# A change to a kernel

A Trainium2 kernel in raw Bass. Each change is traced through the code before it is run; then its result is given, and at the end why.

## The inputs

From the reference program:

~~~python
kernel_name = 'mk_adaln_d1_jaxref_r8_9a4510'
~~~

The reference program's inputs, by name, type and shape:

~~~text
L0_attn_x: float32 [8, 512, 128]
L0_attn_norm_w: float32 [128]
L0_attn_Wq: float32 [64, 128]
L0_attn_Wk: float32 [64, 128]
L0_attn_Wv: float32 [64, 128]
L0_attn_wi_w: float32 [1, 128]
L0_attn_wi_b: float32 [1]
L0_attn_wf_w: float32 [1, 128]
L0_attn_wf_b: float32 [1]
L0_attn_Wo: float32 [64, 128]
L0_attn_bo: float32 [64]
L0_attn_Wout: float32 [128, 64]
L0_ffn_Wr: float32 [128, 8]
L0_ffn_br: float32 [8]
L0_ffn_W1: float32 [8, 128, 256]
L0_ffn_b1: float32 [8, 256]
L0_ffn_W2: float32 [8, 256, 128]
L0_ffn_b2: float32 [8, 128]
L0_c: float32 [8, 128]
L0_wmod: float32 [128, 768]
~~~

## The kernel

This version passes the check below. Parts that the changes do not touch are left out, as marked.

~~~python
import concourse.bass as bass
from concourse import mybir
from contextlib import ExitStack
def adaln_mlstm_moe_kernel(
    nc: bass.Bass,
    x_in: bass.AP,
    norm_w: bass.AP,
    Wq: bass.AP,
    Wk: bass.AP,
    Wv: bass.AP,
    wi_w: bass.AP,
    wi_b: bass.AP,
    wf_w: bass.AP,
    wf_b: bass.AP,
    Wo: bass.AP,
    bo: bass.AP,
    Wout: bass.AP,
    Wr: bass.AP,
    br: bass.AP,
    W1: bass.AP,
    b1: bass.AP,
    W2: bass.AP,
# ... lines 23 to 26 left out
):
# ... lines 28 to 30 left out
    ALU = mybir.AluOpType
    ACT = mybir.ActivationFunctionType
    P = 128
    B, T, D = x_in.shape
    DH = Wq.shape[0]
    E = Wr.shape[1]
    FF = W1.shape[2]
    NT = T // P
    NU = FF // P
    N = E * NU
    LAG = 3
    NMOD = wmod.shape[1] // D
    LN_EPS, RMS_EPS = 1e-5, 1e-6
    SCALE = float(DH) ** -0.5
    FAR = 1e30
    NZ = DH + 2
    NVO = NZ + DH
    NS = DH + 1
    LO, LO2 = 32, 64
    GK = P
    R_C, R_B1, R_WI, R_WF, R_NORM, R_END = 0, B, B + E * NU, B + E * NU + 1, B + E * NU + 2, B + E * NU + 3
    WIDTH = [T - P * j for j in range(NT)]
    START = [sum(WIDTH[:j]) for j in range(NT)]
    NW = sum(WIDTH)
    CONSTS = 8 + E
    POOL_STEPS = (1, 8, 9, 10, 11, 12, 13, 14, 15)
    BEFORE_LAST_STEPS = (1, 8, 12, 13, 15)
    LAST_STEPS = (1, 4, 6, 8, 10, 12)
    WIDE_FILL = {8: 1, 9: 1, 10: 1, 11: 1, 12: 1, 13: 2}
    CHUNKS = ((0, 1), (1, 2), (2, 4), (4, E))
    ctx = ExitStack()
    with ctx:
        def sb(name, shape, dt=fp32):
            return ctx.enter_context(nc.sbuf_tensor(name, shape, dt))
        def sem(name):
            return ctx.enter_context(nc.semaphore(name))
        ident = sb("ident", [P, P])
        ones = sb("ones", [P, P])
        warm = sb("warm", [P, P])
        tri = sb("tri", [P, P])
        far = sb("far", [P, P])
        mean_col = sb("mean_col", [P, 1])
        neg_row = sb("neg_row", [1, T])
        iota_e = sb("iota_e", [P, E])
        minus_half = sb("minus_half", [P, NT])
        mask_e = sb("mask_e", [P, N, E])
        small_rows = sb("small_rows", [R_END, D])
        qk_raw = sb("qk_raw", [2 * DH, D])
        vo_raw = sb("vo_raw", [2 * DH, D])
        wout_raw = sb("wout_raw", [D, DH])
        wmod_sb = sb("wmod_sb", [D, NMOD * D])
        w1_raw = sb("w1_raw", [D, E, FF])
        w2_raw = sb("w2_raw", [P, E, NU, D])
        b2_raw = sb("b2_raw", [GK, D])
        wr_sb = sb("wr_sb", [D, E])
        zb_bc = sb("zb_bc", [P, 2])
        bo_bc = sb("bo_bc", [P, DH])
        br_bc = sb("br_bc", [P, E])
        cols = sb("cols", [P, R_END])
        silu_c = sb("silu_c", [P, B])
        tanh_c = sb("tanh_c", [P, B])
        mods = sb("mods", [P, NMOD, B])
        sign_g = sb("sign_g", [P, 2, B])
        mag_g = sb("mag_g", [P, 2, B])
        wqk = sb("wqk", [D, 2 * DH])
        wvzo = sb("wvzo", [D, NVO])
        woutT = sb("woutT", [DH, D])
        diag_ga = sb("diag_ga", [P, B, D])
        wout_ga = sb("wout_ga", [DH, B, D])
        w1_hi = sb("w1_hi", [D, E, FF], fp32r)
        w1_lo = sb("w1_lo", [D, E, FF], fp32r)
        w2_hi = sb("w2_hi", [P, E, NU, D], fp32r)
        w2_lo = sb("w2_lo", [P, E, NU, D], fp32r)
        neg_b1 = sb("neg_b1", [P, N])
        b1_sel = sb("b1_sel", [P, N, LO2 + E])
        b2_parts3 = sb("b2_parts3", [GK, D], fp32r)
        x_all = sb("x_all", [P, B * T])
        h2_hi = sb("h2_hi", [D, 2 * T], fp32r)
        h2_lo = sb("h2_lo", [D, 2 * T], fp32r)
        gate_rows = sb("gate_rows", [LO2 + E, T])
        gateT = sb("gateT", [GK, 2 * T], fp32r)
        gate_bc = [sb(f"gate_bc{k}", [P, E, T]) for k in range(2)]
        gates_d = nc.dram_tensor("gates_d", [B, E * T], fp32).ap()
        stats = [sb(f"stats{k}", [P, NT, 6]) for k in range(2)]
        mv = [sb(f"mv{k}", [P, NT, 2]) for k in range(2)]
        var_eps = [sb(f"var_eps{k}", [P, NT]) for k in range(2)]
        rstd = [sb(f"rstd{k}", [P, NT]) for k in range(2)]
        xn = [sb(f"xn{k}", [P, NT, D]) for k in range(2)]
        hT = sb("hT", [D, T])
        h_ga = sb("h_ga", [D, T])
        sq = sb("sq", [D, T])
        ms_eps = sb("ms_eps", [P, NT])
        rms = sb("rms", [P, NT])
        rms2 = sb("rms2", [P, NT])
        rms_inv = sb("rms_inv", [P, NT])
        kk = sb("kk", [2 * DH, T], fp32r)
        qq = sb("qq", [2 * DH, T], fp32r)
        qz = sb("qz", [2 * DH, T], fp32r)
        zg = sb("zg", [P, NT, 2])
        zp = sb("zp", [P, NT - 1])
        vs = sb("vs", [P, NT, NS])
        zo = sb("zo", [P, NT, DH])
        th = sb("th", [P, NT, DH])
        a_col = sb("a_col", [P, NT])
        m_row = sb("m_row", [1, T])
        mb = sb("mb", [P, NT, P])
        ew = sb("ew", [P, NW])
        den = sb("den", [P, NT])
        rden = sb("rden", [P, NT])
        uh = sb("uh", [P, NT, DH])
        hh = sb("hh", [P, NT, DH])
        hhT = sb("hhT", [DH, T])
        h2T = sb("h2T", [D, T])
        lg = sb("lg", [P, NT, E])
        mx = sb("mx", [P, NT, 8])
        ix = sb("ix", [P, NT, 8], u32)
        top_d = sb("top_d", [P, NT])
        top_e2 = sb("top_e2", [P, NT])
        top_s = sb("top_s", [P, NT])
        top_g = sb("top_g", [P, 2, NT])
        gate_a = sb("gate_a", [P, NT, E])
        gate_b = sb("gate_b", [P, NT, E])
        gates = sb("gates", [P, NT, LO2 + LO])
        hg = [sb(f"hg{k}", [P, T]) for k in range(4)]
        hg_hi = [sb(f"hg_hi{k}", [P, T], fp32r) for k in range(4)]
        hg_lo = [sb(f"hg_lo{k}", [P, T], fp32r) for k in range(4)]
        y_sb = sb("y_sb", [D, T])
        bank = [ctx.enter_context(nc.psum_tensor(f"bank{k}", [P, 512], fp32)) for k in range(8)]
        up_bank, b2_bank = bank[0:4], bank[4]
        bA, bB, bC = bank[5], bank[6], bank[7]
        s_small = sem("s_small")
# ... lines 162 to 209 left out
        s_kqlo = sem("s_kqlo")
        s_qz = sem("s_qz")
        s_ms = sem("s_ms")
        s_mse = sem("s_mse")
        s_rms = sem("s_rms")
        s_rms2 = sem("s_rms2")
        s_vz = sem("s_vz")
        s_z = sem("s_z")
        s_zp = sem("s_zp")
        s_v = sem("s_v")
        s_zo = sem("s_zo")
        s_th = sem("s_th")
        s_F = sem("s_F")
        s_a = sem("s_a")
        s_aT = sem("s_aT")
        s_M = sem("s_M")
        s_Mb = sem("s_Mb")
        s_mask = sem("s_mask")
        s_E = sem("s_E")
        s_S = sem("s_S")
        s_P = sem("s_P")
        s_pv = sem("s_pv")
        s_den = sem("s_den")
        s_rd = sem("s_rd")
        s_hh = sem("s_hh")
        s_hhT = sem("s_hhT")
        s_hhc = sem("s_hhc")
        s_x1p = sem("s_x1p")
        s_x1 = sem("s_x1")
        s_x2T = sem("s_x2T")
        s_h2 = sem("s_h2")
        s_h2hi = sem("s_h2hi")
        s_h2lo = sem("s_h2lo")
        s_lgp = sem("s_lgp")
        s_lg = sem("s_lg")
        s_mx = sem("s_mx")
        s_ix = sem("s_ix")
        s_td = sem("s_td")
        s_te = sem("s_te")
        s_ts = sem("s_ts")
        s_g1 = sem("s_g1")
        s_g2 = sem("s_g2")
        s_gab2 = sem("s_gab2")
        s_gates = sem("s_gates")
        s_gT = sem("s_gT")
        s_grow = sem("s_grow")
        s_gfirstT = sem("s_gfirstT")
        s_gfirst = sem("s_gfirst")
        s_gst = sem("s_gst")
        s_gbc = [sem(f"s_gbc{k}") for k in range(len(CHUNKS))]
        s_ghi = sem("s_ghi")
        s_glo = sem("s_glo")
        s_up = sem("s_up")
        s_hg = sem("s_hg")
        s_hghi = sem("s_hghi")
        s_lo_dve = sem("s_lo_dve")
        s_lo_pool = sem("s_lo_pool")
        s_dn = sem("s_dn")
        s_ysb = sem("s_ysb")
        s_yT = sem("s_yT")
        s_o = sem("s_o")
        s_out = sem("s_out")
        def vzo(j, start, stop):
            o = j % 2 * NVO
            return (bA, bB)[j // 2][:, o + start:o + stop]
        def gate_bank(start):
            return bank[3] if start else bB
        def y_banks(b):
            return ((bB, 0, T // 2), (bA, T // 2, T)) if b == B - 1 else ((bank[4], 0, T),)
        FIRST_GATE_BANK = {0: bank[4], B - 1: bA}
        block = ctx.enter_context(nc.Block())
        x_v = x_in.rearrange("b (j p) d -> b p j d", p=P)
        out_v = out.rearrange("b (j p) d -> b p j d", p=P)
        def row(ap, b):
            return ap[:, bass.ds(b * T, T)]
        def row2(ap, b):
            return ap[:, b % 2 * T:(b % 2 + 1) * T]
        def bcast(ap, n):
            return ap.unsqueeze(2).to_broadcast([ap.shape[0], ap.shape[1], n])
        def wait_apart(eng, of, value):
            eng.wait_ge(of, value)
        def pool_steps(b):
            return LAST_STEPS if b == B - 1 else BEFORE_LAST_STEPS if b == B - 2 else POOL_STEPS
        def los(b, n, by_pool):
            whole = sum(1 for r in range(b) for m in range(N) if (m in pool_steps(r)) == by_pool)
            return whole + sum(1 for m in range(n + 1) if (m in pool_steps(b)) == by_pool)
        def last_turns(body):
            body(B - 3, True, True, False, lambda n: True)
            body(B - 2, True, False, False, lambda n: True)
            body(B - 1, False, False, False, lambda n: n < N)
        @block.sync
        def _(sp):
            def load_x(b, n, of):
                sp.dma_start(x_all[:, b * T:(b + n) * T].rearrange("p (j d) -> p j d", j=n * NT),
                             x_v[b:b + n].rearrange("b p j d -> p b j d").rearrange("p b j d -> p (b j) d")).then_inc(of, 16)
            sp.dma_start(small_rows[R_C:R_C + B, :], c_in).then_inc(s_small, 16)
            sp.dma_start(small_rows[R_B1:R_WI, :], b1.rearrange("e (u f) -> (e u) f", f=P)).then_inc(s_small, 16)
            sp.dma_start(small_rows[R_WI:R_WF, :], wi_w).then_inc(s_small, 16)
            load_x(0, 1, s_x0)
            sp.dma_start(wout_raw[:, :], Wout).then_inc(s_wqko, 16)
            sp.dma_start(wmod_sb[:, :], wmod).then_inc(s_wmod, 16)
            load_x(1, 1, s_x_row1)
            sp.dma_start(wr_sb[:, :], Wr).then_inc(s_bc, 16)
            sp.dma_start(zb_bc[:, 0:1], wi_b.partition_broadcast(P)).then_inc(s_bc, 16)
            sp.dma_start(zb_bc[:, 1:2], wf_b.partition_broadcast(P)).then_inc(s_bc, 16)
            sp.dma_start(bo_bc[:, :], bo.partition_broadcast(P)).then_inc(s_bc, 16)
            sp.dma_start(br_bc[:, :], br.partition_broadcast(P)).then_inc(s_bc, 16)
            sp.dma_start(w1_raw[:, :, :], W1.rearrange("e h f -> h e f")).then_inc(s_w1, 16)
            sp.dma_start(w2_raw[:, :, :, :].rearrange("f e u h -> f (e u) h"),
                         W2.rearrange("e (u f) h -> f (e u) h", f=P)).then_inc(s_w2, 16)
            sp.dma_start(b2_raw[0:E, :], b2).then_inc(s_b2, 16)
            sp.dma_start(b2_raw[LO:LO + E, :], b2).then_inc(s_b2, 16)
            sp.dma_start(b2_raw[LO2:LO2 + E, :], b2).then_inc(s_b2, 16)
            load_x(2, B - 2, s_x_rest)
            def gates_out(b):
                sp.wait_ge(s_grow, b + 1)
                sp.dma_start(gates_d[b].rearrange("(e t) -> e t", e=E), gate_rows[0:E, :]).then_inc(s_gst, 16)
                if b >= 2:
                    sp.wait_ge(s_hg, (b - 1) * N)
                sp.wait_ge(s_gst, 16 * (b + 1))
                for k, (lo, hi) in enumerate(CHUNKS):
                    if k == 0 and b in FIRST_GATE_BANK:
                        continue
                    sp.dma_start(gate_bc[b % 2][:, lo:hi, :].rearrange("p e t -> p (e t)"),
                                 gates_d[b, lo * T:hi * T].partition_broadcast(P)).then_inc(s_gbc[k], 16)
            gates_out(0)
            for b in range(B):
                if b + 1 < B:
                    gates_out(b + 1)
                halves = y_banks(b)
                for k, (bank_, c0, c1) in enumerate(halves):
                    sp.wait_ge(s_o, b + 1 + k)
                    sp.dma_start(out_v[b, :, c0 // P:c1 // P, :],
                                 row(x_all, b)[:, c0:c1].rearrange("p (j d) -> p j d", d=D)).then_inc(s_out, 16)
            sp.wait_ge(s_out, 16 * (B + 1))
        @block.gpsimd
        def _(pool):
            g = nc.gpsimd
            pool.dma_start(vo_raw[0:DH, :], Wv).then_inc(s_wvo, 16)
            pool.dma_start(vo_raw[DH:2 * DH, :], Wo).then_inc(s_wvo, 16)
            g.memset(ident[:, :], 0.0).then_inc(s_pool, 1)
            g.memset(tri[:, :], 1.0).then_inc(s_pool, 1)
            g.memset(far[:, :], 0.0).then_inc(s_pool, 1)
            g.memset(minus_half[:, :], -0.5).then_inc(s_const, 1)
            g.memset(qz[0:DH, :].bitcast(fp32), 0.0).then_inc(s_const, 1)
            pool.wait_ge(s_pool, 3)
            g.affine_select(out=ident[:, :], in_=ident[:, :], compare_op=ALU.not_equal, fill=1.0, base=0,
                            pattern=[[-1, P]], channel_multiplier=1).then_inc(s_const, 1)
            g.memset(ones[:, :], 1.0).then_inc(s_const, 1)
            g.memset(mean_col[:, :], 1.0 / D).then_inc(s_const, 1)
            g.memset(neg_row[:, :], -3e38).then_inc(s_const, 1)
            for e in range(E):
                g.memset(iota_e[:, e:e + 1], float(e)).then_inc(s_const, 1)
            g.affine_select(out=tri[:, :], in_=tri[:, :], compare_op=ALU.is_ge, fill=0.0, base=0,
                            pattern=[[1, P]], channel_multiplier=-1).then_inc(s_const, 1)
            g.affine_select(out=far[:, :], in_=far[:, :], compare_op=ALU.is_ge, fill=FAR, base=0,
                            pattern=[[1, P]], channel_multiplier=-1).then_inc(s_const, 1)
            pool.wait_ge(s_const, CONSTS)
            def norm(k, b, first=False):
                wait_apart(pool, s_mv[k], b + 1)
                g.tensor_scalar(var_eps[k][:, :], mv[k][:, :, 1], LN_EPS, None, ALU.add).then_inc(s_ve[k], 1)
                if k == 0 and not first:
                    wait_apart(pool, s_xT, b)
                g.tensor_tensor(xn[k][:, :, :], row(x_all, b).rearrange("p (j d) -> p j d", j=NT),
                                bcast(mv[k][:, :, 0], D), ALU.subtract).then_inc(s_xc[k], 1)
                pool.wait_ge(s_ve[k], b + 1)
                g.tensor_tensor(rstd[k][:, :], var_eps[k][:, :], minus_half[:, :], ALU.pow).then_inc(s_rs[k], 1)
                pool.wait_ge(s_xc[k], b + 1)
                wait_apart(pool, s_rs[k], b + 1)
                g.tensor_tensor(xn[k][:, :, :], xn[k][:, :, :], bcast(rstd[k][:, :], D), ALU.mult).then_inc(s_xn[k], 1)
            def body(b, end, start, ahead, live, opening=False):
                m1, m2 = b + 1, b + 2
                for t in range(LAG, N + LAG):
                    if t == 7 and end:
                        norm(1, m1)
                    if t == 8 and start:
                        pool.wait_ge(s_mse, m2 + 1)
                        g.tensor_tensor(rms[:, :], ms_eps[:, :], minus_half[:, :], ALU.pow).then_inc(s_rms, 1)
                    if t == (11 if opening else 9 if b == -2 else 5) and ahead:
                        norm(0, b + 3)
                    if t == 10 and end:
# ... lines 391 to 401 left out
            g.affine_select(out=mask_e[:, :, :], in_=mask_e[:, :, :], compare_op=ALU.not_equal, fill=1.0, base=0,
                            pattern=[[1, E], [0, NU], [-1, E]], channel_multiplier=0).then_inc(s_mask0, 1)
            body(-2, False, True, True, lambda n: False)
            body(-1, True, True, True, lambda n: n >= N, opening=True)
# ... lines 406 to 409 left out
        def _(act):
            a = nc.scalar
            act.dma_start(small_rows[R_WF:R_NORM, :], wf_w).then_inc(s_small, 16)
            act.dma_start(small_rows[R_NORM:R_END, :], norm_w.rearrange("(a n) -> a n", a=1)).then_inc(s_small, 16)
            act.dma_start(qk_raw[0:DH, :], Wq).then_inc(s_wqko, 16)
            act.dma_start(qk_raw[DH:2 * DH, :], Wk).then_inc(s_wqko, 16)
            act.wait_ge(s_cols, 1)
            a.activation(tanh_c[:, :], cols[:, R_C:R_C + B], ACT.Tanh, scale=0.5).then_inc(s_tanhc, 1)
            act.wait_ge(s_mods, 1)
            def weights(p, j):
                last = a.activation(ew[:, START[j]:START[j] + P], mb[:, j, :], ACT.Exp, bias=a_col[:, j:j + 1], scale=-1.0)
                if j < NT - 1:
                    last = a.activation(ew[:, START[j] + P:START[j] + WIDTH[j]], bB[:, P * (j + 1):T],
                                        ACT.Exp, bias=a_col[:, j:j + 1], scale=-1.0)
                last.then_inc(s_E, 1)
            def body(b, end, start, ahead, live, weights_hi=False, opening=False):
                m1, m2 = b + 1, b + 2
                for t in range(LAG, N + LAG):
                    if t == 10 and end:
                        a.activation(row2(h2_hi, m1), bC[:, :], ACT.Identity, bias=mods[:, 3, bass.ds(m1, 1)],
                                     scale=mods[:, 4, bass.ds(m1, 1)]).then_inc(s_h2hi, 1)
                    if t == 7 and start:
                        act.wait_ge(s_qk, m2 + 1)
                        a.activation(kk[DH:2 * DH, :], bB[DH:2 * DH, :], ACT.Copy)
                        a.activation(qq[0:DH, :], bB[0:DH, :], ACT.Copy).then_inc(s_qkT, 1)
                        act.wait_ge(s_qkT, m2 + 1)
                        a.activation(qz[DH:2 * DH, :], qq[0:DH, :], ACT.Copy).then_inc(s_qz, 1)
                    if live(t - 1):
                        k = (t - 1) % 4
                        act.wait_ge(s_hg, b * N + t)
                        a.activation(hg_hi[k][:, :], hg[k][:, :], ACT.Copy).then_inc(s_hghi, 1)
                    if t == N and (opening or b == B - 2):
                        act.wait_ge(s_gfirstT, sorted(FIRST_GATE_BANK).index(m1) + 1)
                        a.activation(gate_bc[m1 % 2][:, 0, :], FIRST_GATE_BANK[m1][:, :], ACT.Copy).then_inc(s_gfirst, 1)
                    if weights_hi and t == 7:
                        act.wait_ge(s_w1, 16)
                        a.activation(w1_hi[:, :, :], w1_raw[:, :, :], ACT.Copy).then_inc(s_whi, 1)
                        act.wait_ge(s_w2, 16)
                        a.activation(w2_hi[:, :, :, :], w2_raw[:, :, :, :], ACT.Copy).then_inc(s_whi, 1)
                    if t == 4 and end:
                        act.wait_ge(s_hhT, m1 + 1)
                        a.activation(hhT[:, :], bB[0:DH, :], ACT.Copy).then_inc(s_hhc, 1)
                    if t == 5 and start:
                        act.wait_ge(s_xT, m2 + 1)
                        a.activation(hT[:, :], bA[:, :], ACT.Identity, bias=mods[:, 0, bass.ds(m2, 1)],
                                     scale=mods[:, 1, bass.ds(m2, 1)]).then_inc(s_hT, 1)
                    if t == 6 and start:
                        a.activation(sq[:, :], bA[:, :], ACT.Square, bias=mods[:, 0, bass.ds(m2, 1)],
                                     scale=mods[:, 1, bass.ds(m2, 1)]).then_inc(s_sq, 1)
                    if t == 8 and start:
                        if m2 == 0:
                            act.wait_ge(s_dve0, 3)
                        a.activation(h_ga[:, :], hT[:, :], ACT.Copy, scale=mods[:, 2, bass.ds(m2, 1)]).then_inc(s_hga, 1)
                    if t == 9 and end:
                        act.wait_ge(s_x2T, m1 + 1)
                        a.activation(h2T[:, :], bC[:, :], ACT.Identity, bias=mods[:, 3, bass.ds(m1, 1)],
                                     scale=mods[:, 4, bass.ds(m1, 1)]).then_inc(s_h2, 1)
                    if t == 10 and start:
                        act.wait_ge(s_zo, m2 + 1)
                        a.activation(th[:, :, :], zo[:, :, :], ACT.Tanh, scale=0.5).then_inc(s_th, 1)
                    if t == 12 and end:
                        act.wait_ge(s_td, m1 + 1)
                        a.activation(top_e2[:, :], top_d[:, :], ACT.Exp).then_inc(s_te, 1)
                    if t == (N - 2 if start else N - 3) and end:
                        act.wait_ge(s_gT, m1 + 1)
                        if m1 >= 1:
                            act.wait_ge(s_gst, 16 * m1)
                            act.wait_ge(s_glo, m1)
                        a.activation(gate_rows[:, :], gate_bank(start)[0:LO2 + E, :], ACT.Copy).then_inc(s_grow, 1)
                    if start and t in (14, 15, 16):
                        if t == 14:
                            act.wait_ge(s_mask, m2 + 1)
                        if t == 16:
                            weights(m2, 3)
                        weights(m2, t - 14)
                    if t == (N if opening else N - 1) and end:
                        act.wait_ge(s_grow, m1 + 1)
                        a.activation(row2(gateT, m1)[0:LO2 + E, :], gate_rows[:, :], ACT.Copy).then_inc(s_ghi, 1)
                if live(N - 1):
                    for k, (y, c0, c1) in enumerate(y_banks(b)):
                        act.wait_ge(s_dn, b * N + N + k)
                        a.activation(y_sb[:, c0:c1], y[:, c0:c1], ACT.Copy, scale=mods[:, 5, bass.ds(b, 1)]).then_inc(s_ysb, 1)
            body(-2, False, True, True, lambda n: False, weights_hi=True)
            body(-1, True, True, True, lambda n: n >= N, opening=True)
            for b in range(B - 3):
                body(b, True, True, True, lambda n: True)
            last_turns(body)
        @block.vector
        def _(dve):
            v = nc.vector
            def norm_stats(k, b):
                for j in range(NT):
                    last = v.bn_stats(stats[k][:, j, :], x_all[:, bass.ds(b * T + j * P, P)])
                last.then_inc(s_st[k], 1)
            def norm_aggr(k, b):
                wait_apart(dve, s_st[k], b + 1)
                for j in range(NT):
                    last = v.bn_aggr(mv[k][:, j, :], stats[k][:, j, :])
                last.then_inc(s_mv[k], 1)
            v.memset(warm[:, :], 0.0).then_inc(s_warm, 1)
            v.memset(gates[:, :, :], 0.0).then_inc(s_gz, 1)
            v.memset(gateT[:, :].bitcast(fp32), 0.0).then_inc(s_zero, 1)
            dve.wait_ge(s_colsT, 1)
            v.tensor_copy(cols[:, :], bank[0][:, 0:R_END]).then_inc(s_cols, 1)
            dve.wait_ge(s_tanhc, 1)
            v.scalar_tensor_tensor(silu_c[:, :], tanh_c[:, :], 1.0, cols[:, R_C:R_C + B], ALU.add, ALU.mult).then_inc(s_silu, 1)
            dve.wait_ge(s_x0, 16)
            norm_stats(0, 0)
            norm_aggr(0, 0)
            dve.wait_ge(s_wT, 1)
            nw = cols[:, R_NORM:R_NORM + 1]
            v.tensor_scalar(wqk[:, :], bank[1][:, 0:2 * DH], nw, SCALE, ALU.mult, ALU.mult)
            v.tensor_scalar(wvzo[:, 0:DH], bank[2][:, 0:DH], nw, None, ALU.mult)
            v.tensor_scalar(wvzo[:, DH:NZ], cols[:, R_WI:R_WF + 1], nw, None, ALU.mult)
            v.tensor_scalar(wvzo[:, NZ:NVO], bank[2][:, DH:2 * DH], nw, None, ALU.mult)
# ... lines 525 to 530 left out
            last.then_inc(s_mods, 1)
            for n, m in enumerate((2, 5)):
                v.tensor_scalar(sign_g[:, n, :], md[:, m, :], 0.0, 1.0, ALU.is_ge, ALU.mult)
                v.tensor_scalar(mods[:, m, :], md[:, m, :], 0.5, 0.25, ALU.mult, ALU.max)
# ... lines 535 to 544 left out
            def row_diag():
                dve.wait_ge(s_dve0, 3)
                v.tensor_tensor(diag_ga[:, :, :], ident[:, :].unsqueeze(1).to_broadcast([P, B, D]),
                                bcast(mods[:, 2, :], D), ALU.mult).then_inc(s_diag, 1)
            def row_weights():
                dve.wait_ge(s_gab, 2)
                for n in range(2):
                    v.scalar_tensor_tensor(wout_ga[:, 4 * n:4 * n + 4, :],
                                           bank[n][0:DH, :].rearrange("p (b d) -> p b d", b=4), 0.5,
                                           woutT[:, :].unsqueeze(1).to_broadcast([DH, 4, D]),
                                           ALU.mult, ALU.mult).then_inc(s_wga, 1)
            def b1_parts():
                dve.wait_ge(s_mask0, 3)
                v.tensor_scalar(neg_b1[:, :], cols[:, R_B1:R_WI], -1.0, None, ALU.mult)
                for o in (0, LO, LO2):
                    last = v.tensor_tensor(b1_sel[:, :, o:o + E], mask_e[:, :, :], bcast(cols[:, R_B1:R_WI], E), ALU.mult)
                last.then_inc(s_b1, 1)
            def b2_sums():
                dve.wait_ge(s_b2w, 1)
                dve.wait_ge(s_b2, 48)
                for o in (0, LO, LO2):
                    last = v.tensor_tensor(b2_raw[o:o + E, :], b2_raw[o:o + E, :], b2_bank[o:o + E, 0:D], ALU.add)
                last.then_inc(s_b2s, 1)
            def b2_split():
                v.memset(b2_parts3[:, :].bitcast(fp32), 0.0).then_inc(s_b2z, 1)
                dve.wait_ge(s_b2z, 1)
                dve.wait_ge(s_b2s, 1)
                for o in (0, LO, LO2):
                    last = v.tensor_copy(b2_parts3[o:o + E, :], b2_raw[o:o + E, :])
                last.then_inc(s_b2h, 1)
                dve.wait_ge(s_b2h, 1)
                v.tensor_tensor(b2_parts3[LO2:LO2 + E, :], b2_raw[LO2:LO2 + E, :], b2_parts3[LO2:LO2 + E, :].bitcast(fp32),
                                ALU.subtract).then_inc(s_b2l, 1)
            def weights_lo(n, q):
                raw, hi, lo = ((w1_raw, w1_hi, w1_lo), (w2_raw, w2_hi, w2_lo))[n]
                dve.wait_ge(s_whi, n + 1)
                v.tensor_tensor(lo[:, 2 * q:2 * q + 2], raw[:, 2 * q:2 * q + 2], hi[:, 2 * q:2 * q + 2].bitcast(fp32),
                                ALU.subtract).then_inc(s_wlo, 1)
            def scores_times_weights(m, j):
                src = (bC[:, 0:T], bA[:, 0:WIDTH[1]], bC[:, 0:WIDTH[2]], bA[:, WIDTH[1]:T])[j]
                dve.wait_ge(s_E, m * NT + (1, 2, 4, 3)[j])
                dve.wait_ge(s_S, m * NT + (1, 3, 4, 3)[j])
                w = ew[:, START[j]:START[j] + WIDTH[j]]
                v.tensor_tensor(w, w, src, ALU.mult).then_inc(s_P, 1)
            def out_rows(b):
                for k, (y, c0, c1) in enumerate(y_banks(b)):
                    dve.wait_ge(s_yT, b + 1 + k)
                    x_row = row(x_all, b)[:, c0:c1]
                    src = bank[4] if k else bC
                    v.tensor_tensor(x_row, x_row, src[:, 0:c1 - c0], ALU.add).then_inc(s_o, 1)
            def body(b, end, start, ahead, live, first=False, opening=False):
                m1, m2 = b + 1, b + 2
                def middle(t):
                    if end:
# ... lines 599 to 604 left out
                        if t == 11:
                            dve.wait_ge(s_lgp, m1 + 1)
                            v.tensor_tensor(lg[:, :, :], bC[:, 0:NT * E].rearrange("p (j e) -> p j e", j=NT),
                                            br_bc[:, :].unsqueeze(1).to_broadcast([P, NT, E]), ALU.add).then_inc(s_lg, 1)
                        if t == 12:
                            dve.wait_ge(s_mx, m1 + 1)
# ... lines 611 to 614 left out
                        if t == 13:
                            dve.wait_ge(s_te, m1 + 1)
                            v.tensor_scalar(top_s[:, :], top_e2[:, :], 1.0, None, ALU.add).then_inc(s_ts, 1)
                            dve.wait_ge(s_ix, m1 + 1)
                            v.tensor_tensor(gate_a[:, :, :], iota_b, ix[:, :, 0:1].to_broadcast([P, NT, E]), ALU.is_equal)
                            v.tensor_tensor(gate_b[:, :, :], iota_b, ix[:, :, 1:2].to_broadcast([P, NT, E]), ALU.is_equal)
                    if start:
                        if t == 7:
# ... lines 623 to 632 left out
                def after(t):
                    if end:
# ... lines 635 to 637 left out
                        if t == 5:
                            dve.wait_ge(s_x1p, m1 + 1)
                            v.tensor_tensor(row(x_all, m1), row(x_all, m1), bC[:, :], ALU.add).then_inc(s_x1, 1)
                        if t == (6 if start else 5):
                            if not start:
                                wait_apart(dve, s_x1, m1 + 1)
# ... lines 644 to 653 left out
                    if end and t == 13:
# ... lines 655 to 659 left out
                        dve.wait_ge(s_gab2, m1 + 1)
                        v.tensor_tensor(gates3, gate_a[:, :, :].unsqueeze(2).to_broadcast([P, NT, 3, E]),
                                        gate_b[:, :, :].unsqueeze(2).to_broadcast([P, NT, 3, E]), ALU.add).then_inc(s_gates, 1)
                    if start:
                        if t == 7:
# ... lines 665 to 668 left out
                            for j in range(NT):
                                last = v.scalar_tensor_tensor(zo[:, j, :], vzo(j, NZ, NVO), rms[:, j:j + 1],
                                                              bo_bc[:, :], ALU.mult, ALU.add)
                            last.then_inc(s_zo, 1)
                            dve.wait_ge(s_vz, m2 + 1)
                            for j in range(NT):
                                last = v.scalar_tensor_tensor(zg[:, j, :], vzo(j, DH, NZ), rms[:, j:j + 1],
                                                              zb_bc[:, :], ALU.mult, ALU.add)
                            last.then_inc(s_z, 1)
                            wait_apart(dve, s_z, m2 + 1)
                            v.tensor_tensor_scan(zp[:, :], ones[:, 0:NT - 1], zg[:, 0:NT - 1, 1], 0.0, ALU.mult, ALU.add).then_inc(s_zp, 1)
                            dve.wait_ge(s_rms2, m2 + 1)
                            for h in range(2):
                                last = v.tensor_tensor(vs[:, 2 * h:2 * h + 2, 0:DH], vz[h][:, :, 0:DH],
                                                       bcast(rms2[:, 2 * h:2 * h + 2], DH), ALU.mult)
                            last.then_inc(s_v, 1)
                        if t == 11:
                            dve.wait_ge(s_F, m2 + 1)
                            v.tensor_tensor(a_col[:, :], zg[:, :, 0], bA[:, F0:F0 + NT], ALU.subtract).then_inc(s_a, 1)
                        if t == (13 if opening else 12):
                            dve.wait_ge(s_aT, m2 + 1)
                            v.tensor_tensor_scan(m_row[0:1, :], bA[0:1, :], neg_row[0:1, :], -3e38, ALU.max, ALU.max).then_inc(s_M, 1)
                        if t == 13:
                            dve.wait_ge(s_Mb, m2 + 1)
                            v.tensor_tensor(mb[:, :, :], bB[:, :].rearrange("p (j t) -> p j t", j=NT),
                                            far[:, :].unsqueeze(1).to_broadcast([P, NT, P]), ALU.add).then_inc(s_mask, 1)
                        if t in (14, 15):
                            scores_times_weights(m2, t - 14)
                        if t == 16 and not opening:
                            scores_times_weights(m2, 3)
                            scores_times_weights(m2, 2)
                    if ahead and t == 4:
                        dve.wait_ge(s_xn[0], b + 3)
                        norm_aggr(0, b + 3)
                for t in range(LAG, N + LAG):
                    if b == B - 1 and t == LAG + 1:
                        out_rows(b - 1)
                    if opening and t == N:
                        scores_times_weights(m2, 3)
                        scores_times_weights(m2, 2)
                    if live(t):
                        n, k = t % N, t % 4
                        own = b if t < N else b + 1
                        if n < NU and own in FIRST_GATE_BANK:
                            dve.wait_ge(s_gfirst, sorted(FIRST_GATE_BANK).index(own) + 1)
                        elif n == 0:
                            dve.wait_ge(s_gbc[0], 16 * own)
                        elif n in [NU * lo for lo, hi in CHUNKS]:
                            dve.wait_ge(s_gbc[[NU * lo for lo, hi in CHUNKS].index(n)], 16 * (own + 1))
                        dve.wait_ge(s_up, b * N + (t + 1))
                        v.scalar_tensor_tensor(hg[k][:, :], up_bank[n % 4][:, :], neg_b1[:, n:n + 1],
                                               gate_bc[own % 2][:, n // NU, :], ALU.max, ALU.mult).then_inc(s_hg, 1)
                    if t == N + 1 and end:
                        dve.wait_ge(s_ghi, m1 + 1)
                        v.tensor_tensor(row2(gateT, m1)[LO:LO + E, :], gate_rows[LO:LO + E, :],
                                        row2(gateT, m1)[LO:LO + E, :].bitcast(fp32), ALU.subtract).then_inc(s_glo, 1)
                    if start or t not in (12, 13):
                        middle(t)
                    if live(t - 1) and (t - 1) % N not in pool_steps(b):
                        k = (t - 1) % 4
                        dve.wait_ge(s_hghi, b * N + t)
                        v.tensor_tensor(hg_lo[k][:, :], hg[k][:, :], hg_hi[k][:, :].bitcast(fp32), ALU.subtract).then_inc(s_lo_dve, 1)
                    if start or t not in (12, 13):
                        after(t)
                    if end and not start and t == 11:
                        for later in (12, 13):
                            middle(later)
                            after(later)
                    if first and t == 6:
                        row_diag()
                    if first and t == 12:
                        row_weights()
                    if first and t == 8:
                        b1_parts()
                    if first and t in (10, 11, 13, 17):
                        weights_lo(0, (10, 11, 13, 17).index(t))
                    if opening and t in (4, 6):
                        weights_lo(1, t - 4)
                        weights_lo(1, t - 3)
                    if opening and t == 6:
                        b2_sums()
                    if opening and t == 10:
                        b2_split()
                if start:
                    dve.wait_ge(s_pv, m2 + 1)
                    v.tensor_tensor(den[:, :], pv[:, :, DH], rms_inv[:, :], ALU.max).then_inc(s_den, 1)
                    dve.wait_ge(s_th, m2 + 1)
                    v.scalar_tensor_tensor(uh[:, :, :], th[:, :, :], 1.0, pv[:, :, 0:DH], ALU.add, ALU.mult)
                    dve.wait_ge(s_den, m2 * 2 + 1)
                    v.scalar_tensor_tensor(den[:, :], pv[:, :, DH], -1.0, den[:, :], ALU.mult, ALU.max).then_inc(s_den, 1)
                if live(N - 1) and b != B - 2:
                    out_rows(b)
            F0 = 8
            gates3 = gates[:, :, :].rearrange("p j (c w) -> p j c w", c=3)[:, :, :, 0:E]
            pv = bA[:, 0:NT * NS].rearrange("p (j n) -> p j n", j=NT)
            vz = [k[:, 0:2 * NVO].rearrange("p (j n) -> p j n", j=2) for k in (bA, bB)]
            iota_b = iota_e[:, :].unsqueeze(1).to_broadcast([P, NT, E])
            dve.wait_ge(s_bc, 80)
            dve.wait_ge(s_x_row1, 16)
# ... lines 768 to 774 left out
        def _(pe):
            t_ = nc.tensor
            def warm_up(n):
                for _ in range(n):
                    t_.matmul(bank[6][:, 0:P], warm[:, :], warm[:, :], start=True, stop=True)
# ... lines 780 to 798 left out
            def row_weights(n):
                pe.wait_ge(s_diag, 1)
                t_.matmul(bank[n][:, :], ones[:, :], diag_ga[:, 4 * n:4 * n + 4, :].rearrange("p b d -> p (b d)"),
                          start=True, stop=True).then_inc(s_gab, 1)
            def scores(j, dst):
                t_.matmul(dst, kk[:, j * P:(j + 1) * P], qq[:, j * P:T], start=True, stop=False)
                t_.matmul(dst, kk[:, j * P:(j + 1) * P], qz[:, j * P:T], start=False, stop=True).then_inc(s_S, 1)
            def chain(b, end, start, t):
# ... lines 807 to 847 left out
                if start:
                    if t == 11:
# ... lines 850 to 852 left out
                        F = bA[:, F0:F0 + NT]
# ... lines 854 to 882 left out
            def keep_busy(n):
                for _ in range(n):
                    t_.matmul(bank[3][:, 0:P], ident[:, :], ones[:, :], start=True, stop=True)
            def keep_busy_wide(n):
                for _ in range(n):
                    t_.matmul(bank[3][:, :], ident[:, :], w1_raw[:, 0:2, :].rearrange("p e f -> p (e f)"), start=True, stop=True)
            def b2_products(n0, n1):
                pe.wait_ge(s_b1, 1)
                pe.wait_ge(s_w2, 16)
                for n in range(n0, n1):
                    last = t_.matmul(b2_bank[0:LO2 + E, 0:D], b1_sel[:, n, :], w2_raw[:, n // NU, n % NU, :],
                                     start=n == 0, stop=n == N - 1)
                if n1 == N:
                    last.then_inc(s_b2w, 1)
            def first_gates(b):
                pe.wait_ge(s_grow, b + 1)
                t_.matmul(FIRST_GATE_BANK[b][:, :], ones[0:1, :], gate_rows[0:1, :], start=True, stop=True).then_inc(s_gfirstT, 1)
            def y_transposes(b):
                for k, (y, c0, c1) in enumerate(y_banks(b)):
                    pe.wait_ge(s_ysb, b + 1 + k)
                    dst = bank[4] if k else bC
                    for c in range(c0, c1, P):
                        last = t_.transpose(dst[:, c - c0:c - c0 + P], y_sb[:, c:c + P], ident[:, :])
                    last.then_inc(s_yT, 1)
            def body(b, end, start, ahead, live, first=False, opening=False):
                for t in range(LAG, N + LAG):
                    if b == B - 2 and t == N - 1:
                        first_gates(B - 1)
                    if first and t > LAG or opening and LAG < t < 8:
                        keep_busy(2)
                    if opening and t == 8:
# ... lines 914 to 920 left out
                    if live(t):
                        n = t % N
                        e, u = divmod(n, NU)
                        own = b if t < N else b + 1
                        if opening and t == N:
                            pe.wait_ge(s_wlo, 4)
                            pe.wait_ge(s_h2lo, 1)
                        if t == N and not opening:
                            pe.wait_ge(s_h2lo, own + 1)
                        if b * N + t >= 4:
                            pe.wait_ge(s_hg, b * N + (t - 3))
                        if t == N - 1 and end and start:
                            pe.wait_ge(s_grow, b + 2)
                        w_hi, w_lo = (w[:, e, u * P:(u + 1) * P] for w in (w1_hi, w1_lo))
                        hx, hl, dst = row2(h2_hi, own), row2(h2_lo, own), up_bank[n % 4][:, :]
                        t_.matmul(dst, w_hi, hx, start=True, stop=False)
                        t_.matmul(dst, w_lo, hx, start=False, stop=False)
                        t_.matmul(dst, w_hi, hl, start=False, stop=True).then_inc(s_up, 1)
                    if live(t - LAG):
                        n, k = (t - LAG) % N, (t - LAG) % 4
                        e, u = divmod(n, NU)
                        w_hi, w_lo = w2_hi[:, e, u, :], w2_lo[:, e, u, :]
                        if b == 0 and n == 0:
# ... lines 944 to 946 left out
                        if n == 0 and b in FIRST_GATE_BANK:
                            pe.wait_ge(s_gfirst, sorted(FIRST_GATE_BANK).index(b) + 1)
                        for part, (y, c0, c1) in enumerate(y_banks(b)):
                            t_.matmul(y[:, c0:c1], w_hi, hg_hi[k][:, c0:c1], start=n == 0, stop=False)
                            t_.matmul(y[:, c0:c1], w_lo, hg_hi[k][:, c0:c1], start=False, stop=False)
# ... lines 952 to 954 left out
                            if n in pool_steps(b):
                                pe.wait_ge(s_lo_pool, los(b, n, True))
                            else:
                                pe.wait_ge(s_lo_dve, los(b, n, False))
                            last = t_.matmul(y[:, c0:c1], w_hi, hg_lo[k][:, c0:c1], start=False, stop=n == N - 1)
                            if part == 0 or n == N - 1:
                                last.then_inc(s_dn, 1)
                    if t == (N - 3 if opening or not start else N - 2) and end:
                        if opening:
                            keep_busy_wide(WIDE_FILL[t])
# ... lines 965 to 1003 left out
_INS = ["L0_attn_x", "L0_attn_norm_w", "L0_attn_Wq", "L0_attn_Wk", "L0_attn_Wv", "L0_attn_wi_w", "L0_attn_wi_b",
        "L0_attn_wf_w", "L0_attn_wf_b", "L0_attn_Wo", "L0_attn_bo", "L0_attn_Wout", "L0_ffn_Wr", "L0_ffn_br",
        "L0_ffn_W1", "L0_ffn_b1", "L0_ffn_W2", "L0_ffn_b2", "L0_c", "L0_wmod"]
def kernel(**inputs):
# ... lines 1008 to 1013 left out
    for name in _INS:
        a = _np.ascontiguousarray(inputs[name])
        arrays[f"in_{name}_dram"] = a
        args.append(nc.dram_tensor(f"in_{name}_dram", a.shape, _mybir.dt.from_np(a.dtype), kind="ExternalInput").ap())
    shape = inputs["L0_attn_x"].shape
    args.append(nc.dram_tensor("out_0_dram", shape, _mybir.dt.float32, kind="ExternalOutput").ap())
# ... lines 1020 to 1023 left out
~~~

## The check

Each version is built for the chip and then run in the instruction-level simulator with its race detector on. The run must end, and the outputs must be finite and agree with the reference within bounds. A version can fail by a data race, a semaphore race, a deadlock, NaN or inf, wrong values, a read of memory that it has not written, or a refusal by the build. The simulator fills memory that was never written with NaN and refuses most reads of bytes that still belong to an earlier tile. The race detector takes semaphore waits and drains, with what follows from them, as order. Queue order serves between TensorE's matmuls and transposes, except in the row-tile case below; on another engine it does not order a compute instruction's write after an earlier compute instruction's read, whatever the distance. It also counts as data races, when nothing orders them, two engines on one PSUM bank and 32-partition quadrant, reads included; two matmuls from different row tiles of one tiling mode into one bank and quadrant; and two Pool instructions in which different Q7 cores both read or both write the same 16 partitions, the cores being counted from each operand's start partition. A wait on an engine's compute instruction covers its earlier compute instructions. Most reads of SBUF or PSUM bytes last written under another tensor's name are refused, padding included.

## Change 1, to the kernel above

~~~diff
--- before.py
+++ after.py
@@ -322,16 +322,14 @@
             sp.dma_start(b2_raw[LO2:LO2 + E, :], b2).then_inc(s_b2, 16)
             load_x(2, B - 2, s_x_rest)
             def gates_out(b):
-                sp.wait_ge(s_grow, b + 1)
-                sp.dma_start(gates_d[b].rearrange("(e t) -> e t", e=E), gate_rows[0:E, :]).then_inc(s_gst, 16)
                 if b >= 2:
                     sp.wait_ge(s_hg, (b - 1) * N)
-                sp.wait_ge(s_gst, 16 * (b + 1))
+                sp.wait_ge(s_grow, b + 1)
                 for k, (lo, hi) in enumerate(CHUNKS):
                     if k == 0 and b in FIRST_GATE_BANK:
                         continue
-                    sp.dma_start(gate_bc[b % 2][:, lo:hi, :].rearrange("p e t -> p (e t)"),
-                                 gates_d[b, lo * T:hi * T].partition_broadcast(P)).then_inc(s_gbc[k], 16)
+                    for e in range(lo, hi):
+                        sp.dma_start(gate_bc[b % 2][:, e, :], gate_rows[e:e + 1, :].unsqueeze(1).to_broadcast([1, P, T])).then_inc(s_gbc[k], 16)
             gates_out(0)
             for b in range(B):
                 if b + 1 < B:
~~~

### Trace

1. The diff has one hunk, in `gates_out` on the SP queue. It drops the store to `gates_d` with its `s_gst` increment and drops the SP wait on `s_gst`. It moves `wait_ge(s_grow, b + 1)` below the `s_hg` wait. It replaces one DMA per chunk by one DMA per expert from `gate_rows[e:e+1, :]` (SBUF, one partition, broadcast over P) into `gate_bc[b % 2][:, e, :]`, each adding 16 to `s_gbc[k]`.

2. Sizes. The step tables reach 15 and `WIDE_FILL` reaches 13. `CHUNKS` is (0,1),(1,2),(2,4),(4,E). `wout_ga` is filled in two groups of four rows, so B = 8. `gates` has three groups of width 32, and `bank` rows hold 512 floats, so T = 512. `w1_raw[:, 0:2, :]` fills a 512-column bank, so FF = 256, NU = 2. `weights_lo(1, ...)` covers pairs q = 0..3, so E = 8 and N = 16.

3. Operand form. The source is [1, 128, 512] with a zero step in its middle dimension, and the destination is [128, 512]. Both name 65536 elements in the same order. Only the source repeats, which the Trainium skill's DMA page allows. The partition comes from dim 0, which has count 1, and the later steps stay inside that row of 512. Whether the builder accepts rank 3 against rank 2 is not printed; no printed line refuses it. The leading size-1 dimension does not fix the engine count.

4. Is the new source written before it is read? ACT writes `gate_rows[:, :]` and increments `s_grow`; SP waits `s_grow >= b + 1` before the loads. Row 0 is covered. DRAM no longer takes part, so removing the SP wait for the store leaves no stale read there.

5. Increments on `s_gbc[k]` per row: k = 0 has 1 DMA (none for rows 0 and 7), k = 1 has 1, k = 2 has 2 (e = 2, 3), k = 3 has 4 (e = 4..7). So a row adds 16, 16, 32 and 64. The DVE waits are unchanged: `dve.wait_ge(s_gbc[...index(n)], 16 * (own + 1))` at n in {0, 2, 4, 8}.

6. Row 0 on DVE. n = 0, 1 wait on `s_gfirst`. n = 2 waits `s_gbc[1] >= 16`, one DMA, sound. n = 4 waits `s_gbc[2] >= 16`, while two DMAs each add 16 with nothing between them on SP. Can the second help meet 16? The Trainium skill's DMA page says each DMA's count climbs as separate engines finish, that two in flight on one semaphore fill each other's count, and that completion is not FIFO per issuing engine. So either DMA, or a mixture, can meet this wait.

7. What is read behind it: n = 4, 5 read `gate_bc[0][:, 2, :]`, and n = 6, 7 read slice 3 with no further gate wait. Slice 3's DMA is not covered by 16 even if the two finish in order. The n = 8 wait on `s_gbc[3] >= 16` has four candidates in flight, and slices 5, 6, 7 have no wait of their own.

8. A middle row: row 3 asks `s_gbc[2] >= 64`, but rows 0 and 1 alone supply 64. From there the wait says nothing about row 3's loads. This repeats the finding, provided the run gets that far.

9. Removed increments: who still waits on `s_gst`? ACT keeps `if m1 >= 1: act.wait_ge(s_gst, 16 * m1)` before rewriting `gate_rows`. The only printed increment was in the removed store; no remaining printed line raises it. For b = 0, m1 = 1, ACT stops at t = 14 waiting for 16 against 0. Then `s_grow` stays 1, SP blocks in `gates_out(1)`, and DVE and PE starve behind ACT. This is a hang on every schedule.

10. Which comes first? DVE's wait at n = 4 is in body b = 0 at t = 4, after the `s_up` waits of earlier steps, which ordinary progress satisfies. ACT's dead wait is at t = 14 of the same body, and its `wait_ge(s_gT, 2)` needs row 1's gates, built from DVE work of t = 11..13. That work sits behind the t = 4 and t = 8 waits in DVE's queue. So the ambiguous waits execute before the hang can form.

11. Reuse of `gate_rows`: ACT's overwrite for row 1 would have relied on the store's completion, and the new loads increment `s_gbc` instead. That write lies behind the dead wait, so it is never reached.

12. Weighing: the ambiguous wait on `s_gbc[2]`, which two unordered DMA increments can meet, is certain to be executed and comes first. It exposes slice 3 to an unordered read as well. The `s_gst` hang follows about ten steps later. The forecast is a failure, expected as a semaphore race on `s_gbc[2]` at row 0.

Verdict before the run: it fails with a semaphore race (chance of passing: 2 in 100).

### Result

The version failed with a semaphore race.

~~~text
SemaphoreRace: DVE (I-1318) waits for semaphore $206 s_gbc2 >= 16, which can be met by SP (I-72) (incremented it to 16) and also by SP (I-73) (incremented it to 32): on hardware the wait may pass after either.
~~~

## Trying a fix

Steps 6 to 9 found this: I-72 and I-73 are the two loads of chunk (2, 4), and I-1318 asks `s_gbc2` for 16. The DVE wait must count hi - lo loads per row. The ACT wait on `s_gst`, now never raised, must go; `s_hg` already supplies its order.

~~~diff
--- before.py
+++ after.py
@@ -472,5 +472,4 @@
                         act.wait_ge(s_gT, m1 + 1)
                         if m1 >= 1:
-                            act.wait_ge(s_gst, 16 * m1)
                             act.wait_ge(s_glo, m1)
                         a.activation(gate_rows[:, :], gate_bank(start)[0:LO2 + E, :], ACT.Copy).then_inc(s_grow, 1)
@@ -713,5 +712,6 @@
                             dve.wait_ge(s_gbc[0], 16 * own)
                         elif n in [NU * lo for lo, hi in CHUNKS]:
-                            dve.wait_ge(s_gbc[[NU * lo for lo, hi in CHUNKS].index(n)], 16 * (own + 1))
+                            chunk = [NU * lo for lo, hi in CHUNKS].index(n)
+                            dve.wait_ge(s_gbc[chunk], 16 * (CHUNKS[chunk][1] - CHUNKS[chunk][0]) * (own + 1))
                         dve.wait_ge(s_up, b * N + (t + 1))
                         v.scalar_tensor_tensor(hg[k][:, :], up_bank[n % 4][:, :], neg_b1[:, n:n + 1],
~~~

Row 0 now waits for 16, 32 and 64, so every load of a chunk is counted. The next row's loads follow `s_grow`, hence DVE's gates after these waits. Before ACT rewrites `gate_rows` it has waited for an `s_hg` of the previous row beyond n = 8, which follows all its loads. New risks are `s_gbc[3]` reaching 512 and a left-out wait on `s_gst`; both seem small. Chance of passing: 88 in 100.

The patched version passed the check.

The pass confirms both edits together; neither was tested alone, and the patched version was not run on a chip. The patch cures the race: each DVE wait covers all loads of its chunk. It keeps the direct loads and gives up nothing of the change. The order through `s_gT` rests partly on left-out lines, a likely reading that the pass supports. `gates_d` and `s_gst` remain declared without a printed use and could go.

## Why change 1 failed

A wait that several unordered increments can meet does not say which DMA has landed: the check's message gives that rule. The Trainium skill's DMA page adds that only the full count does, and reports stale data from such sharing, so on a chip DVE could read a slice of `gate_bc` before its load has landed. One DMA per chunk and row protected the DVE line before. ACT's orphaned `s_gst` wait would hang a chip as well (not run).

The trace in hindsight. The forecast was right. Step 6 decided it, and the result confirms its count. Step 10 correctly placed this wait before the `s_gst` hang.

Step 5 is false in "`16 * (own + 1))` at n in {0, 2, 4, 8}": at n = 0 the code waits `16 * own`, or on `s_gfirst` for rows 0 and 7; only n = 2, 4, 8 use `16 * (own + 1)`.

Step 9's second fault was never reported by a run; the patched version deletes that wait and relies on the `s_hg` wait that ACT makes earlier. Step 3's doubt about the broadcast form is settled for the build and simulator, since the patched version keeps it. Step 10 leans on partly omitted `middle` and `after` lines for row 1's gates.

To carry over. When one DMA is split into several on the same semaphore, recount every wait on it to the full sum of the group (or give each DMA a semaphore of its own), and check that the next group cannot start before that sum is reached. When a DMA is removed, look for waits left on its semaphore.
